# A change to a kernel

A Trainium2 kernel in Tile. Each change is traced through the code before it is run; then its result is given, and at the end why.

## The inputs

The reference program's inputs, by name, type and shape:

~~~text
x: float32 [32, 8, 256, 256]
L0_conv_K_local: float32 [8, 1, 3, 3]
L0_conv_Wp: float32 [128, 8, 3, 3]
L0_conv_bp: float32 [128]
L0_conv_Wu: float32 [8, 128, 1, 1]
L0_conv_bu: float32 [8]
L0_conv_Wg1: float32 [8, 24, 3, 3]
L0_conv_bg1: float32 [8]
L0_conv_Wg2: float32 [8, 8, 1, 1]
L0_conv_bg2: float32 [8]
L1_conv_weight: float32 [8, 8, 3, 3]
L1_conv_bias: float32 [8]
L2_conv_weight: float32 [8, 8, 3, 3]
L2_conv_bias: float32 [8]
L3_conv_weight: float32 [1, 1, 5, 5]
~~~

## The kernel

This version passes the check below.

~~~python
from contextlib import ExitStack
import numpy as np
import concourse.bass as bass
import concourse.tile as tile
from concourse import mybir
from concourse._compat import with_exitstack
F32 = mybir.dt.float32
BF16 = mybir.dt.bfloat16
AF = mybir.ActivationFunctionType
ALU = mybir.AluOpType
AX = mybir.AxisListType
PSUM = bass.MemoryType.PSUM
DRAM = bass.MemoryType.DRAM
P = 128
C = 8
H = W = 256
HB = 16
RB = H // HB
HP, WP = H + 2, W + 2
NPX = RB * W
NCH = NPX // 512
PW = 8
TY, TX = H // RB, W // PW
SY = TY + 1
SN = (TX + 2) * SY + 1
AT = SY + 1
RN = TX * SY - 1
RINGS = (
    (0, 16, PW - 1, PW, -SY, 1, 0),
    (16, 16, 0, PW, SY, 1, 0),
    (32, 8, (RB - 1) * PW, 1, -1 - SY, 3, SY),
    (56, 8, 0, 1, 1 - SY, 3, SY),
)
RING = 80
STEPS = 15
R_, EPS_, BETA_ = 3.9, 0.3, 0.15
FLOOR = -1.0e12
ROUND = 12582912.0
MAX_Q = 127.0
def window(ap, offset, dims):
    return bass.AP(ap.tensor, ap.offset + offset, [list(d) for d in dims])
@with_exitstack
def kernel_body(
    ctx, tc, x, patch, ring, wp, bp, wu, bu, wg1, wga, wgb, bg1, wg2, bg2, w1, b1, w2, b2, w3,
    w3h, eye, gavg, gavr, gsel, out,
):
    nc = tc.nc
    B = x.shape[0]
    keep = ctx.enter_context(tc.tile_pool(name="keep", bufs=1))
    dram = ctx.enter_context(tc.tile_pool(name="dram", bufs=1, space=DRAM))
    small = ctx.enter_context(tc.tile_pool(name="small", bufs=4))
    def const(pool, src, shape, name):
        t = pool.tile(shape, F32, name=name)
        nc.sync.dma_start(t, src)
        return t
    gavg_sb = const(keep, gavg, [P, P], "gavg_sb")
    gavr_sb = const(keep, gavr, [P, P], "gavr_sb")
    gsel_sb = const(keep, gsel, [P, 4], "gsel_sb")
    eye_sb = const(keep, eye, [P, P], "eye_sb")
    ones = keep.tile([P, P], F32, name="ones")
    nc.vector.memset(ones, 1.0)
    stat1 = keep.tile([P, B, 2], F32, name="stat1")
    peak1 = keep.tile([P, B], F32, name="peak1")
    x1_d = [dram.tile([P, NPX], F32, name=f"x1_d{b}") for b in range(B)]
    x3_d = [dram.tile([P, NPX], F32, name=f"x3_d{b}") for b in range(2)]
    def group_stats(psum, bn, dst, avg):
        mv = small.tile([P, 2], F32, name="mv")
        nc.vector.bn_aggr(mv, bn.rearrange("p a b -> p (a b)"))
        ps = psum.tile([P, 512], F32, name="ps")
        nc.tensor.matmul(ps[:, 0:1], avg, mv[:, 0:1], start=True, stop=True)
        nc.vector.tensor_copy(dst[:, 0:1], ps[:, 0:1])
        t = small.tile([P, 4], F32, name="t")
        nc.vector.tensor_tensor(t[:, 0:1], mv[:, 0:1], dst[:, 0:1], ALU.subtract)
        nc.vector.tensor_tensor(t[:, 1:2], t[:, 0:1], t[:, 0:1], ALU.mult)
        nc.vector.tensor_tensor(t[:, 1:2], t[:, 1:2], mv[:, 1:2], ALU.add)
        ps2 = psum.tile([P, 512], F32, name="ps2", tag="ps")
        nc.tensor.matmul(ps2[:, 0:1], avg, t[:, 1:2], start=True, stop=True)
        u = small.tile([P, 4], F32, name="u")
        nc.vector.tensor_scalar(u[:, 0:1], ps2[:, 0:1], 1e-5, None, ALU.add)
        nc.scalar.activation(u[:, 1:2], u[:, 0:1], AF.Sqrt)
        nc.vector.reciprocal(u[:, 2:3], u[:, 1:2])
        nc.vector.tensor_tensor(u[:, 2:3], u[:, 2:3], u[:, 0:1], ALU.mult)
        nc.vector.tensor_tensor(u[:, 3:4], u[:, 2:3], u[:, 1:2], ALU.add)
        nc.vector.tensor_scalar(u[:, 3:4], u[:, 3:4], 0.5, None, ALU.mult)
        nc.vector.reciprocal(dst[:, 1:2], u[:, 3:4])
    def by_group(psum, st):
        sel = small.tile([P, 4, 2], F32, name="sel")
        for j in range(2):
            nc.vector.tensor_scalar(sel[:, :, j], gsel_sb, st[:, j : j + 1], None, ALU.mult)
        ps = psum.tile([P, 512], F32, name="ps")
        nc.tensor.matmul(ps[:, 0:8], ones, sel.rearrange("p a b -> p (a b)"), start=True, stop=True)
        got = small.tile([P, 4, 2], F32, name="got")
        nc.vector.tensor_copy(got.rearrange("p a b -> p (a b)"), ps[:, 0:8])
        return got
    def beside(queue, t, src, q):
        row, long = HB * WP, (HB - 1) * WP - 2
        for i, (p, to, at) in enumerate(((P - C, 1, 0), (0, 0, 1))):
            queue.dma_start(
                t[q + 24 * i : q + 24 * i + 24, :, :].rearrange("p k w -> p (k w)")[
                    :, to * WP : to * WP + long
                ],
                window(src, p * row + at * WP, [[row, C], [1, 3], [1, long]]),
            )
    def top(psum, t, name):
        m = small.tile([P, 1], F32, name=f"m_{name}")
        nc.vector.tensor_reduce(m, t, AX.X, ALU.max, apply_absolute_value=True)
        ps = psum.tile([P, 512], F32, name="ps")
        nc.tensor.matmul(ps[0:1, 0:P], m, eye_sb, start=True, stop=True)
        g = small.tile([1, 1], F32, name=f"g_{name}")
        nc.vector.tensor_reduce(g, ps[0:1, 0:P], AX.X, ALU.max)
        ps2 = psum.tile([P, 512], F32, name="ps2", tag="ps")
        nc.tensor.matmul(ps2[:, 0:1], ones[0:1, :], g, start=True, stop=True)
        got = keep.tile([P, 1], F32, name=f"top_{name}")
        nc.vector.tensor_copy(got, ps2[:, 0:1])
        return got
    with ExitStack() as es:
        wt = es.enter_context(tc.tile_pool(name="wt0", bufs=1))
        dp = es.enter_context(tc.tile_pool(name="drive", bufs=1))
        imp = es.enter_context(tc.tile_pool(name="im", bufs=2))
        qp = es.enter_context(tc.tile_pool(name="quarters", bufs=2))
        hp = es.enter_context(tc.tile_pool(name="h", bufs=3))
        ps_c = es.enter_context(tc.tile_pool(name="ps_c", bufs=3, space=PSUM))
        ps_n = es.enter_context(tc.tile_pool(name="ps_n", bufs=2, space=PSUM))
        psum = es.enter_context(tc.tile_pool(name="ps_a", bufs=3, space=PSUM))
        patch_sb = const(wt, patch, [P, C, P], "patch_sb")
        ring_sb = const(wt, ring, [RING, C, P], "ring_sb")
        wp_sb = const(wt, wp, [72, P], "wp_sb")
        bp_sb = const(wt, bp, [P, 1], "bp_sb")
        wu_sb = const(wt, wu, [P, 2 * P - C], "wu_sb")
        bu_sb = const(wt, bu, [P, 1], "bu_sb")
        wg1_sb = const(wt, wg1, [P, 3, 3, P], "wg1_sb")
        wga_sb = const(wt, wga, [96, P], "wga_sb")
        wgb_sb = const(wt, wgb, [72, P], "wgb_sb")
        bg1_sb = const(wt, bg1, [P, 1], "bg1_sb")
        wg2_sb = const(wt, wg2, [P, P], "wg2_sb")
        bg2_sb = const(wt, bg2, [P, 1], "bg2_sb")
        for t in (patch_sb, ring_sb):
            flat = t.rearrange("p c m -> p (c m)")
            nc.vector.tensor_scalar(flat, flat, -R_ * (1.0 - BETA_) * EPS_, None, ALU.mult)
        for c in range(C):
            nc.vector.scalar_tensor_tensor(
                patch_sb[:, c, :], eye_sb, -R_ * (1.0 - BETA_) * (1.0 - EPS_), patch_sb[:, c, :],
                ALU.mult, ALU.add,
            )
        xb = wt.tile([P, RB, WP], F32, name="xb")
        nh = wt.tile([P, HB, WP], F32, name="nh")
        ha = wt.tile([96, HB, WP], F32, name="ha")
        hb = wt.tile([72, HB, WP], F32, name="hb")
        state = wt.tile([P, C, SN], F32, name="state")
        rings = [wt.tile([RING, 4, SN], F32, name=f"rings{i}") for i in range(2)]
        for t in (xb, nh, ha, hb, state, *rings):
            nc.gpsimd.memset(t, 0.0)
        xn_d = [dram.tile([C, HP, WP], F32, name=f"xn_d{i}") for i in range(3)]
        xr_d = [dram.tile([P, HB, W], F32, name=f"xr_d{i}") for i in range(3)]
        nr_d = [dram.tile([P, HB, WP], F32, name=f"nr_d{i}") for i in range(3)]
        cr_d = [dram.tile([P, HB, WP], F32, name=f"cr_d{i}") for i in range(3)]
        for t in xn_d:
            nc.sync.dma_start(
                window(t, 0, [[HP * WP, C], [(HP - 1) * WP, 2], [1, WP]]),
                nh[0:C, 0:2, :],
            )
        def inner(c):
            return state[:, c, AT : AT + TX * SY].rearrange("p (x y) -> p x y", y=SY)[:, :, 0:TY]
        def spread(half):
            long = 3 * SN + RN
            row = state.ap[0][0]
            to = rings[half].rearrange("p c n -> p (c n)")
            for q, n, p, step, far, m, by in RINGS:
                at = p * row + 4 * half * SN + AT + far
                dims = [[step * row, n]] + ([[by, m]] if m > 1 else []) + [[1, long]]
                nc.sync.dma_start(to[q : q + n * m, 0:long], window(state, at, dims))
        def on_rows(t, width):
            return window(t, 0, [[width, P], [C * HB * width, RB], [1, width]])
        def lattice(b):
            xi = xb[:, :, 1 : 1 + W]
            nc.gpsimd.dma_start(xi, x[b].rearrange("c (k r) w -> (c k) r w", k=HB))
            nc.gpsimd.dma_start(
                on_rows(xr_d[b % 3], W), x[b].rearrange("c (k r) w -> (c k) r w", k=HB)
            )
            bn = small.tile([P, RB, 6], F32, name="bn0")
            for r in range(RB):
                nc.vector.bn_stats(bn[:, r, :], xb[:, r, 1 : 1 + W])
            st = small.tile([P, 2], F32, name="st")
            group_stats(psum, bn, st, gavg_sb)
            yield 3
            flat = dp.tile([P, NPX], F32, name="dr")
            nc.vector.tensor_scalar(
                flat.rearrange("p (x r w) -> p r x w", x=TX, r=RB),
                xi.rearrange("p r (x w) -> p r x w", w=PW),
                st[:, 0:1], st[:, 1:2], ALU.subtract, ALU.mult,
            )
            nc.vector.tensor_scalar(xi, xi, st[:, 0:1], st[:, 1:2], ALU.subtract, ALU.mult)
            nc.gpsimd.dma_start(
                window(xn_d[b % 3], WP, [[HP * WP, C], [RB * WP, HB], [1, RB * WP]]),
                xb.rearrange("p r w -> p (r w)"),
            )
            nc.gpsimd.dma_start(on_rows(nr_d[b % 3], WP), xb)
            yield 3
            for t4 in range(TX // 4):
                ps = psum.tile([P, 512], F32, name="ps")
                for j in range(4):
                    nc.tensor.transpose(
                        ps[:, bass.ts(j, P)], flat[:, bass.ts(4 * t4 + j, P)], eye_sb
                    )
                nc.scalar.copy(flat[:, bass.ts(t4, 512)], ps)
                if t4 % 4 == 3:
                    yield 0.5
            dr = flat.rearrange("p (x c y) -> p c x y", x=TX, c=C)
            for c in range(C):
                v = inner(c)
                nc.vector.scalar_tensor_tensor(
                    v, dr[:, c], 1.0, dr[:, c], ALU.subtract, ALU.mult
                )
                if c % 4 == 3:
                    spread(c // 4)
            nc.scalar.mul(flat, flat, BETA_)
            yield 1
            for step in range(STEPS):
                for half in range(2):
                    for c in range(4 * half, 4 * half + 4):
                        ps = ps_c.tile([P, 512], F32, name="psc")
                        o = ps.rearrange("p (x y) -> p x y", y=TY)
                        v = inner(c)
                        nc.tensor.matmul(o, patch_sb[:, c, :], v, start=True, stop=False)
                        nc.tensor.matmul(
                            o, ring_sb[:, c, :],
                            rings[half][:, c % 4, 0 : TX * SY].rearrange(
                                "p (x y) -> p x y", y=SY
                            )[:, :, 0:TY],
                            start=False, stop=True,
                        )
                        nc.vector.scalar_tensor_tensor(v, o, FLOOR, dr[:, c], ALU.max, ALU.add)
                        if step < STEPS - 1:
                            nc.vector.scalar_tensor_tensor(v, v, 1.0, v, ALU.subtract, ALU.mult)
                        else:
                            nc.vector.tensor_scalar(
                                dr[:, c], v, 0.0001, 1.0 - 0.0001, ALU.max, ALU.min
                            )
                    if step < STEPS - 1:
                        spread(half)
                    yield 1
            for t4 in range(TX // 4):
                ps = psum.tile([P, 512], F32, name="ps")
                for j in range(4):
                    nc.tensor.transpose(
                        ps[:, bass.ts(j, P)], flat[:, bass.ts(4 * t4 + j, P)], eye_sb
                    )
                nc.vector.tensor_copy(
                    xb[:, :, 1 + 32 * t4 : 33 + 32 * t4].rearrange("p r (x w) -> p r x w", w=PW),
                    ps.rearrange("p (x r w) -> p r x w", x=4, r=RB),
                )
                if t4 % 4 == 3:
                    yield 0.5
            nc.gpsimd.dma_start(on_rows(cr_d[b % 3], WP), xb)
        LATTICE = 6 + 0.5 * TX // 16 + 1 + 2 * STEPS + 0.5 * TX // 16
        def beside_two(r2):
            row = HB * WP
            for i, (p, k0, to) in enumerate(((P - C, 2 * r2, 2 * r2 + 1), (0, 2 * r2, 2 * r2 - 1))):
                skip, last = max(0, -to), max(0, to + 2 - HB)
                long = (2 - skip - last) * WP - 2
                nc.sync.dma_start(
                    hb[24 * i : 24 * i + 24, :, :].rearrange("p k w -> p (k w)")[
                        :, (to + skip) * WP : (to + skip) * WP + long
                    ],
                    window(nh, p * row + (k0 + skip) * WP, [[row, C], [1, 3], [1, long]]),
                )
        def gated(b):
            xn, xr, nr, cr = xn_d[b % 3], xr_d[b % 3], nr_d[b % 3], cr_d[b % 3]
            beside(nc.gpsimd, ha, nr, 0)
            beside(nc.gpsimd, ha, cr, 48)
            bn = small.tile([P, NCH, 6], F32, name="bn")
            ext = small.tile([P, 2, NCH], F32, name="ext")
            run = 8 * WP - 2
            def hidden(r2):
                pn = ps_n.tile([P, 512], F32, name="psn")
                late = None
                def second(hh, r):
                    nc.tensor.matmul(
                        pn, wu_sb[:, C * (RB - 1 - r) : C * (RB - 1 - r) + P], hh,
                        start=r == 0, stop=r == RB - 1,
                    )
                for half in range(2):
                    im = imp.tile([72, 2, 8 * WP], F32, name="im")
                    for dy in range(3):
                        for k in range(2):
                            at = ((2 * r2 + k) * RB + 8 * half + dy) * WP
                            nc.scalar.dma_start(
                                im[24 * dy : 24 * dy + 24, k, 0:run],
                                window(xn, at, [[HP * WP, C], [1, 3], [1, run]]),
                            )
                    for j in range(8):
                        ph = psum.tile([P, 512], F32, name="ph", tag="ps")
                        nc.tensor.matmul(
                            ph.rearrange("p (k w) -> p k w", w=W), wp_sb,
                            im[:, :, j * WP : j * WP + W], start=True, stop=True,
                        )
                        hh = hp.tile([P, 512], F32, name="hh")
                        nc.scalar.activation(hh, ph, AF.Relu, bias=bp_sb)
                        if late is not None:
                            second(*late)
                        late = (hh, 8 * half + j)
                        yield
                second(*late)
                nc.scalar.activation(
                    nh[:, 2 * r2 : 2 * r2 + 2, 1 : 1 + W],
                    pn.rearrange("p (k w) -> p k w", w=W), AF.Sigmoid, bias=bu_sb,
                )
                beside_two(r2)
            quarter = {}
            def gate(r2):
                k0 = 2 * r2
                if r2 % 2 == 0:
                    for name, t in (("xq", nr), ("cq", cr)):
                        quarter[name] = qp.tile([P, 4, WP], F32, name=name)
                        nc.scalar.dma_start(quarter[name], t[:, k0 : k0 + 4, :])
                xc = hp.tile([P, 2, W], F32, name="xc", bufs=2)
                nc.scalar.dma_start(xc, xr[:, k0 : k0 + 2, :])
                cq = quarter["cq"][:, 2 * (r2 % 2) : 2 * (r2 % 2) + 2, :]
                xq = quarter["xq"][:, 2 * (r2 % 2) : 2 * (r2 % 2) + 2, :]
                pg = psum.tile([P, 512], F32, name="pg", tag="ps")
                o = pg.rearrange("p (k w) -> p k w", w=W)
                for s, src in enumerate((xq, cq, nh[:, k0 : k0 + 2, :])):
                    for dx in range(3):
                        nc.tensor.matmul(
                            o, wg1_sb[:, s, dx, :], src[:, :, dx : dx + W],
                            start=s == dx == 0, stop=False,
                        )
                    yield
                nc.tensor.matmul(o, wga_sb, ha[:, k0 : k0 + 2, 0:W], start=False, stop=False)
                nc.tensor.matmul(o, wgb_sb, hb[:, k0 : k0 + 2, 0:W], start=False, stop=True)
                g1 = hp.tile([P, 512], F32, name="g1", tag="hh")
                nc.scalar.activation(g1, pg, AF.Relu, bias=bg1_sb)
                yield
                pq = psum.tile([P, 512], F32, name="pq", tag="ps")
                nc.tensor.matmul(pq, wg2_sb, g1, start=True, stop=True)
                gt = hp.tile([P, 2, W], F32, name="gt", tag="hh")
                nc.scalar.activation(gt.rearrange("p r w -> p (r w)"), pq, AF.Sigmoid, bias=bg2_sb)
                ci = cq[:, :, 1 : 1 + W]
                ni = nh[:, k0 : k0 + 2, 1 : 1 + W]
                df = hp.tile([P, 2, W], F32, name="df", bufs=1)
                nc.gpsimd.tensor_tensor(df, ci, ni, ALU.subtract)
                nc.gpsimd.tensor_tensor(gt, gt, df, ALU.mult)
                nc.vector.tensor_tensor(gt, gt, ni, ALU.add)
                nc.vector.tensor_tensor(xc, xc, gt, ALU.add)
                flat = xc.rearrange("p k w -> p (k w)")
                nc.vector.bn_stats(bn[:, r2, :], flat)
                nc.vector.tensor_reduce(ext[:, 0, r2 : r2 + 1], flat, AX.X, ALU.max)
                nc.vector.tensor_reduce(ext[:, 1, r2 : r2 + 1], flat, AX.X, ALU.min)
                nc.gpsimd.dma_start(x1_d[b][:, bass.ts(r2, 512)], flat)
                yield
            for r2 in range(NCH + 1):
                if r2 < NCH:
                    yield from hidden(r2)
                if r2 > 0:
                    yield from gate(r2 - 1)
            st = stat1[:, b, :]
            group_stats(psum, bn, st, gavr_sb)
            ext2 = small.tile([P, 2], F32, name="ext2")
            nc.vector.tensor_reduce(ext2[:, 0:1], ext[:, 0, :], AX.X, ALU.max)
            nc.vector.tensor_reduce(ext2[:, 1:2], ext[:, 1, :], AX.X, ALU.min)
            nc.vector.tensor_scalar(ext2, ext2, st[:, 0:1], st[:, 1:2], ALU.subtract, ALU.mult)
            nc.vector.tensor_reduce(peak1[:, b : b + 1], ext2, AX.X, ALU.max, apply_absolute_value=True)
        GATED = NCH * (RB + 5)
        done = 0
        rest = (None for b in range(B) for _ in gated(b))
        for b in range(B):
            at = 0
            for load in lattice(b):
                at += load
                due = ((b - 1.2) * LATTICE + at) * GATED / LATTICE
                while done < due:
                    next(rest)
                    done += 1
        for _ in rest:
            pass
    with ExitStack() as es:
        wt = es.enter_context(tc.tile_pool(name="wt1", bufs=1))
        two = es.enter_context(tc.tile_pool(name="two", bufs=2))
        psum = es.enter_context(tc.tile_pool(name="ps_b", bufs=3, space=PSUM))
        ps_v = es.enter_context(tc.tile_pool(name="ps_v", bufs=5, space=PSUM))
        w1_sb = const(wt, w1, [P, 4, P], "w1_sb")
        b1_sb = const(wt, b1, [P, 1], "b1_sb")
        w2_sb = const(wt, w2, [P, 4, P], "w2_sb")
        b2_sb = const(wt, b2, [P, 1], "b2_sb")
        w3_sb = const(wt, w3, [P, 5, P], "w3_sb")
        w3h_sb = const(wt, w3h, [72, 2, P], "w3h_sb")
        w1f = w1_sb.rearrange("p a b -> p (a b)")
        sc = wt.tile([P, 4], F32, name="sc")
        for j, m in ((0, top(psum, peak1, "x")), (1, top(psum, w1f, "w"))):
            nc.vector.reciprocal(sc[:, j : j + 1], m)
            nc.vector.tensor_scalar(sc[:, j : j + 1], sc[:, j : j + 1], MAX_Q, None, ALU.mult)
        nc.vector.tensor_tensor(sc[:, 2:3], sc[:, 0:1], sc[:, 1:2], ALU.mult)
        nc.vector.reciprocal(sc[:, 3:4], sc[:, 2:3])
        def quantize(dst, t, s):
            nc.vector.tensor_scalar(t, t, s, MAX_Q, ALU.mult, ALU.min)
            nc.vector.tensor_scalar(t, t, -MAX_Q, ROUND, ALU.max, ALU.add)
            nc.scalar.activation(dst, t, AF.Copy, bias=-ROUND)
        w1_bf = wt.tile([P, 4, P], BF16, name="w1_bf")
        quantize(w1_bf.rearrange("p a b -> p (a b)"), w1f, sc[:, 1:2])
        qh = wt.tile([P, HB, WP], BF16, name="qh")
        qb = wt.tile([72, HB, WP], BF16, name="qb")
        xh = wt.tile([P, HB, WP], F32, name="xh")
        xb2 = wt.tile([72, HB, WP], F32, name="xb2")
        xr = wt.tile([P, 2, C, W + 4], F32, name="xr")
        xr2 = wt.tile([72, C, W + 4], F32, name="xr2")
        for t in (qh, qb, xh, xb2, xr, xr2):
            nc.gpsimd.memset(t, 0.0)
        def conv3(src, near, w, i):
            ps = ps_v.tile([P, 512], F32, name="psv")
            o = ps.rearrange("p (k w) -> p k w", w=W)
            for dx in range(3):
                nc.tensor.matmul(
                    o, w[:, dx, :], src[:, 2 * i : 2 * i + 2, dx : dx + W],
                    start=dx == 0, stop=False,
                )
            nc.tensor.matmul(
                o, w[0:72, 3, :], near[:, 2 * i : 2 * i + 2, 0:W], start=False, stop=True
            )
            return ps
        def layer1(b):
            x1 = two.tile([P, NPX], F32, name="x1")
            nc.gpsimd.dma_start(x1, x1_d[b])
            for k in range(4):
                t = two.tile([P, 1024], F32, name="tq")
                nc.vector.tensor_scalar(
                    t, x1[:, bass.ts(k, 1024)], stat1[:, b, 0:1], stat1[:, b, 1:2],
                    ALU.subtract, ALU.mult,
                )
                quantize(
                    qh[:, 4 * k : 4 * k + 4, 1 : 1 + W],
                    t.rearrange("p (r w) -> p r w", w=W), sc[:, 0:1],
                )
            beside(nc.sync, qb, qh, 0)
            x2 = two.tile([P, NPX], F32, name="x2")
            bn = small.tile([P, NCH, 6], F32, name="bn")
            for i in range(NCH):
                ps = conv3(qh, qb, w1_bf, i)
                c = x2[:, bass.ts(i, 512)]
                nc.scalar.activation(c, ps, AF.Identity, bias=b1_sb, scale=sc[:, 3:4])
                nc.vector.tensor_tensor(c, c, x1[:, bass.ts(i, 512)], ALU.add)
                nc.vector.bn_stats(bn[:, i, :], c)
            st = small.tile([P, 2], F32, name="st2")
            group_stats(psum, bn, st, gavr_sb)
            return x2, st
        def layer2(b, x2, st):
            nc.vector.tensor_scalar(
                xh[:, :, 1 : 1 + W], x2.rearrange("p (k w) -> p k w", w=W),
                st[:, 0:1], st[:, 1:2], ALU.subtract, ALU.mult,
            )
            beside(nc.sync, xb2, xh, 0)
            bn = small.tile([P, NCH, 6], F32, name="bn")
            for i in range(NCH):
                ps = conv3(xh, xb2, w2_sb, i)
                c = x2[:, bass.ts(i, 512)]
                nc.vector.scalar_tensor_tensor(c, ps, b2_sb, c, ALU.add, ALU.add)
                nc.vector.bn_stats(bn[:, i, :], c)
            x3 = x3_d[b % 2]
            nc.gpsimd.dma_start(x3, x2)
            st3 = small.tile([P, 2], F32, name="st3")
            group_stats(psum, bn, st3, gavr_sb)
            gs = by_group(psum, st3)
            y = two.tile([P, 2, C, W], F32, name="y")
            for k in range(HB):
                nc.gpsimd.dma_start(
                    y[RB * (k % 8) : RB * (k % 8) + RB, k // 8, :, :],
                    window(x3, k * W, [[C * NPX, RB], [NPX, C], [1, W]]),
                )
            return y, gs
        def layer3(b, y, gs):
            for g in range(4):
                for k in range(2):
                    nc.vector.tensor_scalar(
                        xr[:, k, 2 * g : 2 * g + 2, 2 : 2 + W], y[:, k, 2 * g : 2 * g + 2, :],
                        gs[:, g, 0:1], gs[:, g, 1:2], ALU.subtract, ALU.mult,
                    )
            wide = C * (W + 4)
            for k, p, other in ((0, 0, 1), (1, P - 2, 0)):
                nc.sync.dma_start(
                    xr2[10 * k : 10 * k + 10].rearrange("p c w -> p (c w)")[:, 0 : wide - 4],
                    window(xr, (2 * p + other) * wide, [[2 * wide, 2], [1, 5], [1, wide - 4]]),
                )
            for g in range(4):
                for k in range(2):
                    ps = ps_v.tile([P, 512], F32, name="psv")
                    o = ps.rearrange("p (c w) -> p c w", w=W)
                    for dx in range(5):
                        nc.tensor.matmul(
                            o, w3_sb[:, dx, :], xr[:, k, 2 * g : 2 * g + 2, dx : dx + W],
                            start=dx == 0, stop=False,
                        )
                    nc.tensor.matmul(
                        o, w3h_sb[:, k, :], xr2[:, 2 * g : 2 * g + 2, 0:W],
                        start=False, stop=True,
                    )
                    c = y[:, k, 2 * g : 2 * g + 2, :]
                    nc.vector.tensor_tensor(c, o, c, ALU.add)
            for k in range(2):
                nc.sync.dma_start(
                    out[b, :, k * P : (k + 1) * P, :].rearrange("c p w -> p c w"), y[:, k, :, :]
                )
        twos, threes = {}, {}
        for b in range(B + 3):
            if b >= 3:
                layer3(b - 3, *threes.pop(b - 3))
            if 1 <= b <= B:
                threes[b - 1] = layer2(b - 1, *twos.pop(b - 1))
            if b < B:
                twos[b] = layer1(b)
def laid_out(inputs):
    f = np.float32
    K = inputs["L0_conv_K_local"]
    rows = np.arange(P)
    w3 = np.zeros((P, 5, P), f)
    w3h = np.zeros((72, 2, P), f)
    k5 = inputs["L3_conv_weight"][0, 0]
    patch = np.zeros((P, C, P), f)
    ring = np.zeros((RING, C, P), f)
    for m in rows:
        for dy in range(3):
            for dx in range(3):
                y, x = m // PW + dy - 1, m % PW + dx - 1
                far = (-SY if x < 0 else SY if x >= PW else 0) + (-1 if y < 0 else y >= RB)
                p = y % RB * PW + x % PW
                if far == 0:
                    patch[p, :, m] = K[:, 0, dy, dx]
                for q, n, p0, step, far0, count, by in RINGS:
                    for j in range(count):
                        i, off = divmod(p - p0, step)
                        if far0 + j * by == far and off == 0 and 0 <= i < n:
                            ring[q + i * count + j, :, m] = K[:, 0, dy, dx]
    for dy in range(5):
        for m in rows:
            k = m + dy - 2
            if k < 0:
                w3h[10 + 5 * (k + 2) : 15 + 5 * (k + 2), 1, m] = k5[dy]
            elif k >= P:
                w3h[5 * (k - P) : 5 * (k - P) + 5, 0, m] = k5[dy]
            else:
                w3[k, :, m] = k5[dy]
    def on_rows(w):
        o, i = w.shape[:2]
        a = np.zeros((RB, i, 3, RB, o), f)
        for r in range(RB):
            for dy in range(3):
                if 0 <= r + dy - 1 < RB:
                    a[r + dy - 1, :, :, r, :] = w[:, :, dy, :].transpose(1, 2, 0)
        return a.reshape(RB * i, 3, RB * o)
    def beside(w):
        o, i = w.shape[:2]
        a = np.zeros((2, i, 3, RB, o), f)
        a[0, :, :, 0, :] = w[:, :, 0, :].transpose(1, 2, 0)
        a[1, :, :, RB - 1, :] = w[:, :, 2, :].transpose(1, 2, 0)
        return a.reshape(6 * i, RB * o)
    def whole(w):
        a = np.zeros((P, 4, P), f)
        a[:, 0:3] = on_rows(w)
        a[0 : 6 * w.shape[1], 3] = beside(w)
        return a
    def per_row(v):
        return np.tile(v, RB)[:, None]
    Wg1 = inputs["L0_conv_Wg1"]
    parts = [Wg1[:, C * s : C * s + C] for s in range(3)]
    wgb = np.zeros((72, P), f)
    wgb[0:48] = beside(parts[2])
    wu = np.zeros((P, 2 * P - C), f)
    wu[:, P - C : P] = inputs["L0_conv_Wu"][:, :, 0, 0].T
    wg2 = np.zeros((RB, C, RB, C), f)
    for r in range(RB):
        wg2[r, :, r, :] = inputs["L0_conv_Wg2"][:, :, 0, 0].T
    pair = np.arange(P) % C // 2
    gavr = (pair[:, None] == pair).astype(f) / f(32)
    gavg = np.zeros((P, P), f)
    gsel = np.zeros((P, 4), f)
    for g in range(4):
        gavg[32 * g : 32 * g + 32, 32 * g : 32 * g + 32] = 1 / 32
        gsel[2 * g, g] = 1
    arrays = dict(
        x=inputs["x"],
        patch=patch,
        ring=ring,
        wp=inputs["L0_conv_Wp"].transpose(2, 1, 3, 0).reshape(72, P),
        bp=inputs["L0_conv_bp"][:, None],
        wu=wu,
        bu=per_row(inputs["L0_conv_bu"]),
        wg1=np.stack([on_rows(w) for w in parts], 1),
        wga=np.concatenate([beside(w) for w in parts[:2]]),
        wgb=wgb,
        bg1=per_row(inputs["L0_conv_bg1"]),
        wg2=wg2.reshape(P, P),
        bg2=per_row(inputs["L0_conv_bg2"]),
        w1=whole(inputs["L1_conv_weight"]),
        b1=per_row(inputs["L1_conv_bias"]),
        w2=whole(inputs["L2_conv_weight"]),
        b2=per_row(inputs["L2_conv_bias"]),
        w3=w3,
        w3h=w3h,
        eye=np.eye(P, dtype=f),
        gavg=gavg,
        gavr=gavr,
        gsel=gsel,
    )
    return {k: np.ascontiguousarray(v) for k, v in arrays.items()}
def program(arrays):
    import concourse.bacc as bacc
    nc = bacc.Bacc("TRN2", target_bir_lowering=False, num_devices=1)
    args = {
        name: nc.dram_tensor(f"in_{name}", a.shape, F32, kind="ExternalInput").ap()
        for name, a in arrays.items()
    }
    out = nc.dram_tensor("out", arrays["x"].shape, F32, kind="ExternalOutput").ap()
    with tile.TileContext(nc) as tc:
        kernel_body(tc, **args, out=out)
    return nc
def kernel(**inputs):
    from concourse.bass_utils import run_bass_kernel_spmd
    arrays = laid_out({k: np.asarray(v) for k, v in inputs.items()})
    nc = program(arrays)
    r = run_bass_kernel_spmd(nc, [{f"in_{k}": a for k, a in arrays.items()}], core_ids=[0])
    return r.results[0]["out"]
~~~

## The check

Each version is built for the chip and then run in the instruction-level simulator with its race detector on. The run must end, and the outputs must be finite and agree with the reference within bounds. A version can fail by a data race, a semaphore race, a deadlock, NaN or inf, wrong values, a read of memory that it has not written, or a refusal by the build. The simulator fills memory that was never written with NaN and refuses most reads of bytes that still belong to an earlier tile. Tile gives a tile its slot at its first write; tiles of one tag take their slots in the order in which the code first writes them, while other ready work may be reordered; a deadlock over slots is found when the kernel is built.

## Change 1, to the kernel above

~~~diff
--- before.py
+++ after.py
@@ -126,7 +126,7 @@
         ring_sb = const(wt, ring, [RING, C, P], "ring_sb")
         wp_sb = const(wt, wp, [72, P], "wp_sb")
         bp_sb = const(wt, bp, [P, 1], "bp_sb")
-        wu_sb = const(wt, wu, [P, 2 * P - C], "wu_sb")
+        wu_sb = const(wt, wu, [P, 4, 32], "wu_sb")
         bu_sb = const(wt, bu, [P, 1], "bu_sb")
         wg1_sb = const(wt, wg1, [P, 3, 3, P], "wg1_sb")
         wga_sb = const(wt, wga, [96, P], "wga_sb")
@@ -143,21 +143,24 @@
                 ALU.mult, ALU.add,
             )
         xb = wt.tile([P, RB, WP], F32, name="xb")
-        nh = wt.tile([P, HB, WP], F32, name="nh")
-        ha = wt.tile([96, HB, WP], F32, name="ha")
-        hb = wt.tile([72, HB, WP], F32, name="hb")
+        nh = wt.tile([P, HB + 2, WP], F32, name="nh")
+        hbs = [wt.tile([72, 2, WP], F32, name=f"hb{i}") for i in range(2)]
         state = wt.tile([P, C, SN], F32, name="state")
         rings = [wt.tile([RING, 4, SN], F32, name=f"rings{i}") for i in range(2)]
-        for t in (xb, nh, ha, hb, state, *rings):
+        for t in (xb, nh, *hbs, state, *rings):
             nc.gpsimd.memset(t, 0.0)
         xn_d = [dram.tile([C, HP, WP], F32, name=f"xn_d{i}") for i in range(3)]
         xr_d = [dram.tile([P, HB, W], F32, name=f"xr_d{i}") for i in range(3)]
-        nr_d = [dram.tile([P, HB, WP], F32, name=f"nr_d{i}") for i in range(3)]
-        cr_d = [dram.tile([P, HB, WP], F32, name=f"cr_d{i}") for i in range(3)]
+        nr_d = [dram.tile([P, HB + 2, WP], F32, name=f"nr_d{i}") for i in range(3)]
+        cr_d = [dram.tile([P, HB + 2, WP], F32, name=f"cr_d{i}") for i in range(3)]
         for t in xn_d:
             nc.sync.dma_start(
                 window(t, 0, [[HP * WP, C], [(HP - 1) * WP, 2], [1, WP]]),
                 nh[0:C, 0:2, :],
+            )
+        for t in (*nr_d, *cr_d):
+            nc.sync.dma_start(
+                window(t, 0, [[(HB + 2) * WP, P], [(HB + 1) * WP, 2], [1, WP]]), nh[:, 0:2, :]
             )
         def inner(c):
             return state[:, c, AT : AT + TX * SY].rearrange("p (x y) -> p x y", y=SY)[:, :, 0:TY]
@@ -169,20 +172,22 @@
                 at = p * row + 4 * half * SN + AT + far
                 dims = [[step * row, n]] + ([[by, m]] if m > 1 else []) + [[1, long]]
                 nc.sync.dma_start(to[q : q + n * m, 0:long], window(state, at, dims))
-        def on_rows(t, width):
-            return window(t, 0, [[width, P], [C * HB * width, RB], [1, width]])
+        def on_rows(t, width, blocks, first):
+            row = blocks * width
+            return window(t, first * width, [[width, P], [C * row, RB], [1, width]])
         def lattice(b):
             xi = xb[:, :, 1 : 1 + W]
-            nc.gpsimd.dma_start(xi, x[b].rearrange("c (k r) w -> (c k) r w", k=HB))
-            nc.gpsimd.dma_start(
-                on_rows(xr_d[b % 3], W), x[b].rearrange("c (k r) w -> (c k) r w", k=HB)
-            )
+            nc.sync.dma_start(xi, x[b].rearrange("c (k r) w -> (c k) r w", k=HB))
+            nc.sync.dma_start(
+                on_rows(xr_d[b % 3], W, HB, 0), x[b].rearrange("c (k r) w -> (c k) r w", k=HB)
+            )
+            yield 6
             bn = small.tile([P, RB, 6], F32, name="bn0")
             for r in range(RB):
                 nc.vector.bn_stats(bn[:, r, :], xb[:, r, 1 : 1 + W])
             st = small.tile([P, 2], F32, name="st")
             group_stats(psum, bn, st, gavg_sb)
-            yield 3
+            yield 2
             flat = dp.tile([P, NPX], F32, name="dr")
             nc.vector.tensor_scalar(
                 flat.rearrange("p (x r w) -> p r x w", x=TX, r=RB),
@@ -190,11 +195,11 @@
                 st[:, 0:1], st[:, 1:2], ALU.subtract, ALU.mult,
             )
             nc.vector.tensor_scalar(xi, xi, st[:, 0:1], st[:, 1:2], ALU.subtract, ALU.mult)
-            nc.gpsimd.dma_start(
+            nc.sync.dma_start(
                 window(xn_d[b % 3], WP, [[HP * WP, C], [RB * WP, HB], [1, RB * WP]]),
                 xb.rearrange("p r w -> p (r w)"),
             )
-            nc.gpsimd.dma_start(on_rows(nr_d[b % 3], WP), xb)
+            nc.sync.dma_start(on_rows(nr_d[b % 3], WP, HB + 2, 1), xb)
             yield 3
             for t4 in range(TX // 4):
                 ps = psum.tile([P, 512], F32, name="ps")
@@ -214,7 +219,7 @@
                 if c % 4 == 3:
                     spread(c // 4)
             nc.scalar.mul(flat, flat, BETA_)
-            yield 1
+            yield 1.5
             for step in range(STEPS):
                 for half in range(2):
                     for c in range(4 * half, 4 * half + 4):
@@ -251,95 +256,104 @@
                 )
                 if t4 % 4 == 3:
                     yield 0.5
-            nc.gpsimd.dma_start(on_rows(cr_d[b % 3], WP), xb)
-        LATTICE = 6 + 0.5 * TX // 16 + 1 + 2 * STEPS + 0.5 * TX // 16
-        def beside_two(r2):
-            row = HB * WP
-            for i, (p, k0, to) in enumerate(((P - C, 2 * r2, 2 * r2 + 1), (0, 2 * r2, 2 * r2 - 1))):
-                skip, last = max(0, -to), max(0, to + 2 - HB)
-                long = (2 - skip - last) * WP - 2
-                nc.sync.dma_start(
-                    hb[24 * i : 24 * i + 24, :, :].rearrange("p k w -> p (k w)")[
-                        :, (to + skip) * WP : (to + skip) * WP + long
+            nc.sync.dma_start(on_rows(cr_d[b % 3], WP, HB + 2, 1), xb)
+        LATTICE = 11 + 1 + 1.5 + 2 * STEPS + 1
+        def beside_blocks(queue, t, src, q, k0, n):
+            row, long = (HB + 2) * WP, n * WP - 2
+            for i, (p, k) in enumerate(((P - C, k0), (0, k0 + 2))):
+                queue.dma_start(
+                    t[q + 24 * i : q + 24 * i + 24, :, :].rearrange("p k w -> p (k w)")[
+                        :, 0:long
                     ],
-                    window(nh, p * row + (k0 + skip) * WP, [[row, C], [1, 3], [1, long]]),
+                    window(src, p * row + k * WP, [[row, C], [1, 3], [1, long]]),
                 )
         def gated(b):
             xn, xr, nr, cr = xn_d[b % 3], xr_d[b % 3], nr_d[b % 3], cr_d[b % 3]
-            beside(nc.gpsimd, ha, nr, 0)
-            beside(nc.gpsimd, ha, cr, 48)
             bn = small.tile([P, NCH, 6], F32, name="bn")
             ext = small.tile([P, 2, NCH], F32, name="ext")
             run = 8 * WP - 2
             def hidden(r2):
-                pn = ps_n.tile([P, 512], F32, name="psn")
-                late = None
-                def second(hh, r):
-                    nc.tensor.matmul(
-                        pn, wu_sb[:, C * (RB - 1 - r) : C * (RB - 1 - r) + P], hh,
-                        start=r == 0, stop=r == RB - 1,
-                    )
+                pn = ps_n.tile([P, 512], F32, name="pn")
+                late = []
+                def second():
+                    for hh, r in late:
+                        q, i = divmod(r, 4)
+                        nc.tensor.matmul(
+                            pn[32 * q : 32 * q + 32, :], wu_sb[:, i, :], hh,
+                            start=i == 0, stop=i == 3,
+                        )
+                    late.clear()
                 for half in range(2):
                     im = imp.tile([72, 2, 8 * WP], F32, name="im")
                     for dy in range(3):
                         for k in range(2):
                             at = ((2 * r2 + k) * RB + 8 * half + dy) * WP
-                            nc.scalar.dma_start(
+                            nc.gpsimd.dma_start(
                                 im[24 * dy : 24 * dy + 24, k, 0:run],
                                 window(xn, at, [[HP * WP, C], [1, 3], [1, run]]),
                             )
-                    for j in range(8):
-                        ph = psum.tile([P, 512], F32, name="ph", tag="ps")
-                        nc.tensor.matmul(
-                            ph.rearrange("p (k w) -> p k w", w=W), wp_sb,
-                            im[:, :, j * WP : j * WP + W], start=True, stop=True,
-                        )
-                        hh = hp.tile([P, 512], F32, name="hh")
-                        nc.scalar.activation(hh, ph, AF.Relu, bias=bp_sb)
-                        if late is not None:
-                            second(*late)
-                        late = (hh, 8 * half + j)
-                        yield
-                second(*late)
+                    for rows in ((0, 4, 1, 5), (2, 6, 3, 7)):
+                        four = []
+                        for i, j in enumerate(rows):
+                            ph = psum.tile([P, 512], F32, name="ph", tag="ps")
+                            nc.tensor.matmul(
+                                ph.rearrange("p (k w) -> p k w", w=W), wp_sb,
+                                im[:, :, j * WP : j * WP + W], start=True, stop=True,
+                            )
+                            hh = hp.tile([P, 512], F32, name="hh", bufs=6)
+                            nc.scalar.activation(hh, ph, AF.Relu, bias=bp_sb)
+                            four.append((hh, 8 * half + j))
+                            if i == 1:
+                                second()
+                            yield
+                        late += four
+                second()
                 nc.scalar.activation(
-                    nh[:, 2 * r2 : 2 * r2 + 2, 1 : 1 + W],
+                    nh[:, 1 + 2 * r2 : 3 + 2 * r2, 1 : 1 + W],
                     pn.rearrange("p (k w) -> p k w", w=W), AF.Sigmoid, bias=bu_sb,
                 )
-                beside_two(r2)
+                if r2 > 0:
+                    beside_blocks(nc.scalar, hbs[(r2 - 1) % 2], nh, 0, 2 * r2 - 2, 2)
+                if r2 == NCH - 1:
+                    beside_blocks(nc.scalar, hbs[r2 % 2], nh, 0, 2 * r2, 2)
             quarter = {}
             def gate(r2):
                 k0 = 2 * r2
                 if r2 % 2 == 0:
                     for name, t in (("xq", nr), ("cq", cr)):
                         quarter[name] = qp.tile([P, 4, WP], F32, name=name)
-                        nc.scalar.dma_start(quarter[name], t[:, k0 : k0 + 4, :])
+                        nc.scalar.dma_start(quarter[name], t[:, k0 + 1 : k0 + 5, :])
+                    quarter["ha"] = qp.tile([96, 4, WP], F32, name="ha")
+                    for q, t in ((0, nr), (48, cr)):
+                        beside_blocks(nc.scalar, quarter["ha"], t, q, k0, 4)
                 xc = hp.tile([P, 2, W], F32, name="xc", bufs=2)
                 nc.scalar.dma_start(xc, xr[:, k0 : k0 + 2, :])
-                cq = quarter["cq"][:, 2 * (r2 % 2) : 2 * (r2 % 2) + 2, :]
-                xq = quarter["xq"][:, 2 * (r2 % 2) : 2 * (r2 % 2) + 2, :]
-                pg = psum.tile([P, 512], F32, name="pg", tag="ps")
+                xq, cq, ha = (
+                    quarter[n][:, 2 * (r2 % 2) : 2 * (r2 % 2) + 2, :] for n in ("xq", "cq", "ha")
+                )
+                pg = ps_n.tile([P, 512], F32, name="pg", tag="pn")
                 o = pg.rearrange("p (k w) -> p k w", w=W)
-                for s, src in enumerate((xq, cq, nh[:, k0 : k0 + 2, :])):
+                for s, src in enumerate((xq, cq, nh[:, k0 + 1 : k0 + 3, :])):
                     for dx in range(3):
                         nc.tensor.matmul(
                             o, wg1_sb[:, s, dx, :], src[:, :, dx : dx + W],
                             start=s == dx == 0, stop=False,
                         )
                     yield
-                nc.tensor.matmul(o, wga_sb, ha[:, k0 : k0 + 2, 0:W], start=False, stop=False)
-                nc.tensor.matmul(o, wgb_sb, hb[:, k0 : k0 + 2, 0:W], start=False, stop=True)
-                g1 = hp.tile([P, 512], F32, name="g1", tag="hh")
+                nc.tensor.matmul(o, wga_sb, ha[:, :, 0:W], start=False, stop=False)
+                nc.tensor.matmul(o, wgb_sb, hbs[r2 % 2][:, :, 0:W], start=False, stop=True)
+                g1 = hp.tile([P, 512], F32, name="g1", tag="gt", bufs=2)
                 nc.scalar.activation(g1, pg, AF.Relu, bias=bg1_sb)
                 yield
                 pq = psum.tile([P, 512], F32, name="pq", tag="ps")
                 nc.tensor.matmul(pq, wg2_sb, g1, start=True, stop=True)
-                gt = hp.tile([P, 2, W], F32, name="gt", tag="hh")
+                gt = hp.tile([P, 2, W], F32, name="gt", tag="gt", bufs=2)
                 nc.scalar.activation(gt.rearrange("p r w -> p (r w)"), pq, AF.Sigmoid, bias=bg2_sb)
                 ci = cq[:, :, 1 : 1 + W]
-                ni = nh[:, k0 : k0 + 2, 1 : 1 + W]
+                ni = nh[:, k0 + 1 : k0 + 3, 1 : 1 + W]
                 df = hp.tile([P, 2, W], F32, name="df", bufs=1)
-                nc.gpsimd.tensor_tensor(df, ci, ni, ALU.subtract)
-                nc.gpsimd.tensor_tensor(gt, gt, df, ALU.mult)
+                nc.vector.tensor_tensor(df, ci, ni, ALU.subtract)
+                nc.vector.tensor_tensor(gt, gt, df, ALU.mult)
                 nc.vector.tensor_tensor(gt, gt, ni, ALU.add)
                 nc.vector.tensor_tensor(xc, xc, gt, ALU.add)
                 flat = xc.rearrange("p k w -> p (k w)")
@@ -348,11 +362,15 @@
                 nc.vector.tensor_reduce(ext[:, 1, r2 : r2 + 1], flat, AX.X, ALU.min)
                 nc.gpsimd.dma_start(x1_d[b][:, bass.ts(r2, 512)], flat)
                 yield
-            for r2 in range(NCH + 1):
-                if r2 < NCH:
-                    yield from hidden(r2)
-                if r2 > 0:
-                    yield from gate(r2 - 1)
+            gates = (None for r2 in range(NCH) for _ in gate(r2))
+            for r2 in range(NCH):
+                for i, _ in enumerate(hidden(r2)):
+                    yield
+                    if r2 > 1 and i % 3 == 2:
+                        next(gates)
+                        yield
+            for _ in gates:
+                yield
             st = stat1[:, b, :]
             group_stats(psum, bn, st, gavr_sb)
             ext2 = small.tile([P, 2], F32, name="ext2")
@@ -367,7 +385,7 @@
             at = 0
             for load in lattice(b):
                 at += load
-                due = ((b - 1.2) * LATTICE + at) * GATED / LATTICE
+                due = ((b - 1.25) * LATTICE + at) * GATED / LATTICE
                 while done < due:
                     next(rest)
                     done += 1
@@ -562,8 +580,9 @@
     parts = [Wg1[:, C * s : C * s + C] for s in range(3)]
     wgb = np.zeros((72, P), f)
     wgb[0:48] = beside(parts[2])
-    wu = np.zeros((P, 2 * P - C), f)
-    wu[:, P - C : P] = inputs["L0_conv_Wu"][:, :, 0, 0].T
+    wu = np.zeros((P, 4, 4, C), f)
+    for r in range(4):
+        wu[:, r, r] = inputs["L0_conv_Wu"][:, :, 0, 0].T
     wg2 = np.zeros((RB, C, RB, C), f)
     for r in range(RB):
         wg2[r, :, r, :] = inputs["L0_conv_Wg2"][:, :, 0, 0].T
@@ -580,7 +599,7 @@
         ring=ring,
         wp=inputs["L0_conv_Wp"].transpose(2, 1, 3, 0).reshape(72, P),
         bp=inputs["L0_conv_bp"][:, None],
-        wu=wu,
+        wu=wu.reshape(P, 4, 4 * C),
         bu=per_row(inputs["L0_conv_bu"]),
         wg1=np.stack([on_rows(w) for w in parts], 1),
         wga=np.concatenate([beside(w) for w in parts[:2]]),
~~~

### Trace

1. Hunks in order.
- `wu_sb` becomes [P,4,32].
- `nh` gains two blocks. `ha` and `hb` leave `wt`, and two `hbs` of [72,2,WP] arrive.
- `nr_d` and `cr_d` become [P, HB+2, WP], with a zero fill of blocks 0 and 17.
- `on_rows` gains `blocks` and `first`.
- The lattice DMAs move from gpsimd to sync, and the yields change.
- `beside_two` becomes `beside_blocks`.
- `hidden` writes `pn` by 32-partition quadrants, with `hh` at 6 buffers.
- `gate` takes `ha` from the `qp` pool, `pg` from tag `pn`, and `g1`/`gt` from tag `gt`. `df` and the multiply move to vector.
- The gates interleave differently, and `due` uses 1.25.
- The host builds `wu` as [P,4,4,C].

2. `wu`. `wu[:, r, r]` is [128,8], so slice i has its weights in columns 8i..8i+7. The output is `pn[32 * q : 32 * q + 32, :]` with r = 4q+i, so row r lands on partitions 32q+8i = 8r, as the old shifted window did. The operand is [128,32] and the output starts at 0/32/64/96, which the tensor-engine page allows.

3. Do the interleaved groups in one bank clear each other? Half 0 issues r = 0,4,1,5,2,6,3,7, so quadrant 0 sees i = 0,1,2,3 and so does quadrant 1. Half 1 does the same for quadrants 2 and 3. The Trainium skill's PSUM page says that `first_mm` clears the bank only over the quadrants written, and that groups in different quadrants are independent. Each quadrant gets `start=i == 0` first. Closed.

4. `hh` slots. At the second group, `late` holds four and i = 0,1 add two, making six. Then `second()` reads the four, and i = 2 takes a freed slot. At the end of `hidden` the last `second()` drains them. No cycle exists.

5. `ps_n` slots, two for `pn` and `pg`. In hidden(2), gate(0) first writes `pg` after i=2. `pn` is first written by `second()` at i=5. `pg` is read by the `g1` activation at gate step 4, after i=11, and `pn` by the sigmoid at the end. The next `pg` finds a free slot. PSUM totals 3+2+3 = 8 banks.

6. Trip counts. `hidden` yields 16 times, and i%3==2 holds at 2,5,8,11,14, which is five steps, exactly one gate. Total: 128 + 30 + 10 = 168 = `GATED`. The largest `due` is (B-1.25)*168, so `next(rest)` does not run out. Work on gated(b) would need at > 1.25 LATTICE during lattice(b), so it is always traced after lattice(b).

7. `hbs`. hidden(r2) ends by filling `hbs[(r2-1)%2]`, whose last reader gate(r2-3) is traced earlier. At r2=7 it fills `hbs[0]` for gate(6) and `hbs[1]` for gate(7), after gate(5) finished at i=14. `nh` indices k0..k0+3 are image blocks k0-1..k0+2, all produced by then or zero pads.

8. `ha` in `qp`. The fill is 4*258-2 = 1030 elements, and the last read is 3*258+255 = 1029, so it is covered. The largest source block index is 17, inside 18. SBUF changes by about -33024+2064+4128-480+8256+6144+4096, a decrease.

9. `on_rows`, the address arithmetic. The source `xb` has partition p = c*16+k. The destination is `window(t, first * width, [[width, P], [C * row, RB], [1, width]])`, so element (p, r) goes to block number 1 + p + r*8*18 in units of WP. The tile is [P, 18, WP] with partition r*8+c, so the right place is (r*8+c)*18 + 1 + k. The code gives r*144 + c*16 + k + 1. Do they agree?
- c=0: 1+k on both sides.
- c=1, k=0: the code gives 17 and the tile needs 19. Block 17 of partition 0 is its zero pad, now overwritten.
- c=4, k=0: the code gives 65 and the tile needs 73.
- c=7, k=15: the code gives 128 and the tile needs 142.

With 16 blocks the single step `[width, P]` was exact because c*16 was the channel pitch. With 18 it is not. `xr_d` passes `HB, 0` and stays right.

10. What is left unwritten? For r=0 the writes cover blocks 1..128. The zero fill `window(t, 0, [[(HB + 2) * WP, P], [(HB + 1) * WP, 2], [1, WP]])` covers c*18 and c*18+17, the last being 143. So blocks 129..142, which are blocks 3..16 of the partition with c=7, have no writer in any `nr_d` or `cr_d`. The same holds for every r.

11. Is that region read? gate(0) has k0=0 and runs `nc.scalar.dma_start(quarter[name], t[:, k0 + 1 : k0 + 5, :])`, which takes blocks 1..4 of all partitions. Blocks 3 and 4 of partitions 7, 15, ..., 127 were never written. `beside_blocks` on `nr` with partitions P-C..P-1 also reads partition 127 at blocks 3 and up. gate(1) then feeds `xq[:, 2:4]` to the matmul, where NaN times a zero weight still gives NaN across the outputs. The first touch is the quarter load of image 0.

12. Remaining places. `df` and the multiply on vector have SBUF operands starting at partition 0, which is legal. The moved DMAs are plain fp32 copies, legal on sync. The zero fill of the DRAM pads reads `nh` after its memset.

13. Weighing. The build finds nothing illegal, no slot cycle appears, and dependencies on the DRAM tiles are tracked. The certain fault on every schedule is the `on_rows` pitch. It misplaces channels 1..7, and it leaves fourteen blocks of each c=7 row unwritten before gate(0) reads them. The read of never-written DRAM comes before any comparison of values. The same fault could be reported as NaN once the bytes are used, or as wrong values if the bytes happened to be finite. The forecast is a failure by an uninitialised read.

Verdict before the run: it reads memory that it has not written, or goes out of bounds (chance of passing: 2 in 100).

### Result

The version produced NaN or inf.

~~~text
NonfiniteError: nr_d0_187 has 8256 nan elements, 6.25%
~~~

## Trying a fix

Steps 9 to 11 found this. `nr_d0` lacks blocks 3 and 4, of the four loaded, on the 16 partitions with c=7: 16*2*258 = 8256 elements, 6.25% of 128*4*258. Channels need an 18-block pitch; `cr_d` needs the same repair, while `xr_d` is right.

~~~diff
--- before.py
+++ after.py
@@ -176,4 +176,11 @@
             row = blocks * width
             return window(t, first * width, [[width, P], [C * row, RB], [1, width]])
+        def pad_rows(t):
+            row = (HB + 2) * WP
+            for c in range(C):
+                nc.sync.dma_start(
+                    window(t, c * row + WP, [[WP, HB], [C * row, RB], [1, WP]]),
+                    xb[c * HB : c * HB + HB, :, :],
+                )
         def lattice(b):
             xi = xb[:, :, 1 : 1 + W]
@@ -200,5 +207,5 @@
                 xb.rearrange("p r w -> p (r w)"),
             )
-            nc.sync.dma_start(on_rows(nr_d[b % 3], WP, HB + 2, 1), xb)
+            pad_rows(nr_d[b % 3])
             yield 3
             for t4 in range(TX // 4):
@@ -257,5 +264,5 @@
                 if t4 % 4 == 3:
                     yield 0.5
-            nc.sync.dma_start(on_rows(cr_d[b % 3], WP, HB + 2, 1), xb)
+            pad_rows(cr_d[b % 3])
         LATTICE = 11 + 1 + 1.5 + 2 * STEPS + 1
         def beside_blocks(queue, t, src, q, k0, n):
~~~

Each channel now lands at (r*8+c)*18 + 1 + k, so blocks 1 to 16 of every partition are written and the zero pads 0 and 17 survive. Each copy keeps three dimensions on both sides. Eight copies replace one, twice per image, with no new tile or slot. The remaining risk is a fault hidden so far in the quadrant groups of `pn` or in the neighbour copies; their indices recount correctly, so a pass is likely. Chance of passing: 86 in 100.

The patched version passed the check.

The run passed, so the channel pitch was the only fault that the check found; the patched version was not run on a chip. The patch cures the fault: each `nr_d` and `cr_d` tile that a gate reads is written whole and its zero pads survive. It gives up the single copy per tile, for eight of 16 partitions each. `on_rows` still takes `blocks` and `first`, is now used for `xr_d` alone, and would misplace channels again for any `blocks` other than `HB`.

## Why change 1 failed

One step over a folded (c, k) index is exact only if a channel's pitch is `HB` steps. The rule is the code's address arithmetic; the NaN fill is the check's. The one-step pattern also stands in the original kernel, where `[P, HB, WP]` made it exact. A chip would be harmed (not run): channels 1 to 7 are misplaced, and the fourteen blocks without a writer on each partition with c=7 hold whatever DRAM held.

The trace in hindsight. The cause was found, but the kind of report was misjudged. Step 9 decided it, and steps 10 and 11 hold.

Step 13 is false in "The forecast is a failure by an uninitialised read": the run reported `NonfiniteError`. Its "unwritten before gate(0) reads them" is too wide: of the fourteen blocks, gate(0) loads only 3, 4 and, on partition 7, 5.

The failing run did not settle the later gates; the patched version's pass covers them under the check, with the quadrant groups, slots and neighbour copies of steps 3 to 8 unchanged.

To carry over. When padding changes the pitch of an outer index of a tile, recompute every hand-built `window` that folds this index and an inner one into one step, at the first, second and last value of the outer index, and list the blocks left without a writer. Under this check, unwritten DRAM that a DMA loads may be reported as NaN in the source tensor.
